# Last attention batch: probability transposes alternate between two PSUM banks, with new waits for each bank

A Trainium2 kernel in raw Bass, reviewed for correctness before it was run.

## The reference

~~~python
import numpy as np
import jax
import jax.numpy as jnp
def _softmax(x, axis=-1):
    return jax.nn.softmax(x, axis=axis)
def _gelu(x):
    return jax.nn.gelu(x, approximate=True)
def _silu(x):
    return jax.nn.silu(x)
def _sigmoid(x):
    return jax.nn.sigmoid(x)
def _layernorm(x, axis=-1, eps=1e-05):
    m = jnp.mean(x, axis=axis, keepdims=True)
    v = jnp.var(x, axis=axis, keepdims=True)
    return (x - m) / jnp.sqrt(v + eps)
def _scatter_add(tgt, idx, src, axis=0):
    return tgt.at[idx].add(src)
def _segment_sum(src, seg, n):
    return jax.ops.segment_sum(src, seg, n)
kernel_name = 'mk_flamingo_gated_d2_seqx_r4_b09ec0'
def setup_inputs(seed: int=0):
    np.random.seed(seed)
    _w = jnp.asarray
    def _rec_inputs():
        import jax
        import jax.numpy as jnp
        _rk = jax.random.key(seed)
        x = -0.0005146 + 1 * jax.random.normal(jax.random.fold_in(_rk, 1), (32, 256, 256), jnp.float32)
        _lenS = 256 - jax.random.randint(jax.random.fold_in(_rk, 7), (32,), 0, max(1, 256 // 4) + 1, jnp.int32)
        _lenS2 = 120 - jax.random.randint(jax.random.fold_in(_rk, 8), (32,), 0, max(1, 120 // 4) + 1, jnp.int32)
        _ctx_1024P = jax.random.normal(jax.random.fold_in(_rk, 11), (32, 16, 256), jnp.float32)
        _ctx_1024c = jax.random.dirichlet(jax.random.fold_in(_rk, 511), 0.3 * jnp.ones((16,), jnp.float32), (32, 120))
        _ctx_1024t = jnp.einsum('bsk,bkd->bsd', _ctx_1024c, _ctx_1024P)
        _ctx_1024t = _ctx_1024t * jax.lax.rsqrt(jnp.mean(jnp.square(_ctx_1024t)) + 1e-12) * 0.953939
        ctx_1024 = -0.000125008 + 0.999885 * (_ctx_1024t + 0.3 * jax.random.normal(jax.random.fold_in(_rk, 611), (32, 120, 256), jnp.float32))
        _validS = jnp.arange(256)[None, :] < _lenS[:, None]
        _validS2 = jnp.arange(120)[None, :] < _lenS2[:, None]
        _causal = jnp.tril(jnp.ones((256, 256), dtype=bool))
        mask_BxS2_bf1 = jnp.ones((32, 120), dtype=bool)
        _g = jax.random.normal(jax.random.fold_in(_rk, 9001), (2, 2), jnp.float32)
        _g = jnp.sign(_g) * jnp.maximum(jnp.abs(_g), 1.0) + (_g == 0) * 1.0
        g_xattn = _g[0]
        g_ffn = _g[1]
        return (x, ctx_1024, mask_BxS2_bf1, g_xattn, g_ffn)
    x, ctx_1024, mask_BxS2_bf1, g_xattn, g_ffn = _rec_inputs()
    def _L0_xattn_setup():
        import jax, jax.numpy as jnp
        import numpy as np
        H, DH = (8, 64)
        EPS = 1e-05
        def _ln(x, g, b):
            m = x.mean(-1, keepdims=True)
            v = ((x - m) ** 2).mean(-1, keepdims=True)
            return (x - m) / jnp.sqrt(v + EPS) * g + b
        key = jax.random.key(seed)
        ks = jax.random.split(key, 5)
        B, N, L, D = (4, 2048, 128, 256)
        inner = H * DH
        return {'x': jax.random.normal(ks[0], (B, N, D), jnp.float32), 'latents': jax.random.normal(ks[1], (B, L, D), jnp.float32), 'mask': jnp.ones((B, N), dtype=bool), 'g_x': jnp.ones((D,), jnp.float32), 'b_x': jnp.zeros((D,), jnp.float32), 'g_l': jnp.ones((D,), jnp.float32), 'b_l': jnp.zeros((D,), jnp.float32), 'w_q': jax.random.normal(ks[2], (D, inner), jnp.float32) * D ** (-0.5), 'w_kv': jax.random.normal(ks[3], (D, 2 * inner), jnp.float32) * D ** (-0.5), 'w_out': jax.random.normal(ks[4], (inner, D), jnp.float32) * inner ** (-0.5), 'g_o': jnp.ones((D,), jnp.float32), 'b_o': jnp.zeros((D,), jnp.float32)}
    _L0_xattn_all = _L0_xattn_setup()
    _L0_xattn_in = {k: v for k, v in _L0_xattn_all.items() if k in ('g_x', 'b_x', 'g_l', 'b_l', 'w_q', 'w_kv', 'w_out', 'g_o', 'b_o')}
    del _L0_xattn_all
    def _L0_ffn_setup():
        import jax, jax.numpy as jnp
        import numpy as np
        E = 8
        K = 2
        CAPACITY_FACTOR = 1.25
        key = jax.random.key(seed)
        ks = jax.random.split(key, 4)
        B, T, C, H = (8, 512, 256, 1024)
        x = jax.random.normal(ks[0], (B, T, C), jnp.float32)
        Wr = jax.random.normal(ks[1], (C, E), jnp.float32) * 0.02
        br = jnp.zeros((E,), jnp.float32)
        W1 = jax.random.normal(ks[2], (E, C, H), jnp.float32) * 0.02
        b1 = jnp.zeros((E, H), jnp.float32)
        W2 = jax.random.normal(ks[3], (E, H, C), jnp.float32) * 0.02
        b2 = jnp.zeros((E, C), jnp.float32)
        return {'x': x, 'Wr': Wr, 'br': br, 'W1': W1, 'b1': b1, 'W2': W2, 'b2': b2}
    _L0_ffn_all = _L0_ffn_setup()
    _L0_ffn_in = {k: v for k, v in _L0_ffn_all.items() if k in ('Wr', 'br', 'W1', 'b1', 'W2', 'b2')}
    del _L0_ffn_all
    def _L1_xattn_setup():
        import jax, jax.numpy as jnp
        import numpy as np
        DIM = 256
        NUM_HEADS = 16
        HEAD_DIM = DIM // NUM_HEADS
        B, L = (4, 1024)
        def _heads(x):
            Bb, Ll, _ = x.shape
            return x.reshape(Bb, Ll, NUM_HEADS, HEAD_DIM).transpose(0, 2, 1, 3)
        key = jax.random.key(seed)
        ks = jax.random.split(key, 11)
        s = 1.0 / np.sqrt(DIM)
        inp = {'q_seq': jax.random.normal(ks[0], (B, L, DIM), jnp.float32), 'k_seq': jax.random.normal(ks[1], (B, L, DIM), jnp.float32), 'v_seq': jax.random.normal(ks[2], (B, L, DIM), jnp.float32), 'Wq': jax.random.normal(ks[3], (DIM, DIM), jnp.float32) * s, 'bq': jax.random.normal(ks[4], (DIM,), jnp.float32) * s, 'Wk': jax.random.normal(ks[5], (DIM, DIM), jnp.float32) * s, 'bk': jax.random.normal(ks[6], (DIM,), jnp.float32) * s, 'Wv': jax.random.normal(ks[7], (DIM, DIM), jnp.float32) * s, 'bv': jax.random.normal(ks[8], (DIM,), jnp.float32) * s, 'Wo': jax.random.normal(ks[9], (DIM, DIM), jnp.float32) * s, 'bo': jax.random.normal(ks[10], (DIM,), jnp.float32) * s, 'extract_common': 1}
        return inp
    _L1_xattn_all = _L1_xattn_setup()
    _L1_xattn_in = {k: v for k, v in _L1_xattn_all.items() if k in ('Wq', 'bq', 'Wk', 'bk', 'Wv', 'bv', 'Wo', 'bo')}
    del _L1_xattn_all
    def _L1_ffn_setup():
        import jax, jax.numpy as jnp
        import numpy as np
        from jax import lax
        H = 256
        E = 8
        E_MLP = E - 4
        TOP_K = 2
        I = 128
        KC = 4
        SHARED_SCALE = 1.0
        key = jax.random.key(seed)
        ks = jax.random.split(key, 8)
        B, S = (4, 1024)
        s_h = 1.0 / np.sqrt(H)
        s_i = 1.0 / np.sqrt(I)
        return {'hidden_states': jax.random.normal(ks[0], (B, S, H), dtype=jnp.float32), 'Wr': jax.random.normal(ks[1], (H, E), dtype=jnp.float32) * s_h, 'router_bias': jnp.zeros((E,), dtype=jnp.float32), 'Wg': jax.random.normal(ks[2], (E_MLP, H, I), dtype=jnp.float32) * s_h, 'Wu': jax.random.normal(ks[3], (E_MLP, H, I), dtype=jnp.float32) * s_h, 'Wd': jax.random.normal(ks[4], (E_MLP, I, H), dtype=jnp.float32) * s_i, 'conv_w': jax.random.normal(ks[5], (KC, 1, H), dtype=jnp.float32) * (1.0 / np.sqrt(KC)), 'conv_b': jnp.zeros((H,), dtype=jnp.float32)}
    _L1_ffn_all = _L1_ffn_setup()
    _L1_ffn_in = {k: v for k, v in _L1_ffn_all.items() if k in ('Wr', 'router_bias', 'Wg', 'Wu', 'Wd', 'conv_w', 'conv_b')}
    del _L1_ffn_all
    return {'x': x, 'ctx_1024': ctx_1024, 'mask_BxS2_bf1': mask_BxS2_bf1, 'g_xattn': g_xattn, 'g_ffn': g_ffn, 'L0_xattn_g_x': _L0_xattn_in['g_x'], 'L0_xattn_b_x': _L0_xattn_in['b_x'], 'L0_xattn_g_l': _L0_xattn_in['g_l'], 'L0_xattn_b_l': _L0_xattn_in['b_l'], 'L0_xattn_w_q': _L0_xattn_in['w_q'], 'L0_xattn_w_kv': _L0_xattn_in['w_kv'], 'L0_xattn_w_out': _L0_xattn_in['w_out'], 'L0_xattn_g_o': _L0_xattn_in['g_o'], 'L0_xattn_b_o': _L0_xattn_in['b_o'], 'L0_ffn_Wr': _L0_ffn_in['Wr'], 'L0_ffn_br': _L0_ffn_in['br'], 'L0_ffn_W1': _L0_ffn_in['W1'], 'L0_ffn_b1': _L0_ffn_in['b1'], 'L0_ffn_W2': _L0_ffn_in['W2'], 'L0_ffn_b2': _L0_ffn_in['b2'], 'L1_xattn_Wq': _L1_xattn_in['Wq'], 'L1_xattn_bq': _L1_xattn_in['bq'], 'L1_xattn_Wk': _L1_xattn_in['Wk'], 'L1_xattn_bk': _L1_xattn_in['bk'], 'L1_xattn_Wv': _L1_xattn_in['Wv'], 'L1_xattn_bv': _L1_xattn_in['bv'], 'L1_xattn_Wo': _L1_xattn_in['Wo'], 'L1_xattn_bo': _L1_xattn_in['bo'], 'L1_ffn_Wr': _L1_ffn_in['Wr'], 'L1_ffn_router_bias': _L1_ffn_in['router_bias'], 'L1_ffn_Wg': _L1_ffn_in['Wg'], 'L1_ffn_Wu': _L1_ffn_in['Wu'], 'L1_ffn_Wd': _L1_ffn_in['Wd'], 'L1_ffn_conv_w': _L1_ffn_in['conv_w'], 'L1_ffn_conv_b': _L1_ffn_in['conv_b']}
def reference(x, ctx_1024, mask_BxS2_bf1, g_xattn, g_ffn, L0_xattn_g_x, L0_xattn_b_x, L0_xattn_g_l, L0_xattn_b_l, L0_xattn_w_q, L0_xattn_w_kv, L0_xattn_w_out, L0_xattn_g_o, L0_xattn_b_o, L0_ffn_Wr, L0_ffn_br, L0_ffn_W1, L0_ffn_b1, L0_ffn_W2, L0_ffn_b2, L1_xattn_Wq, L1_xattn_bq, L1_xattn_Wk, L1_xattn_bk, L1_xattn_Wv, L1_xattn_bv, L1_xattn_Wo, L1_xattn_bo, L1_ffn_Wr, L1_ffn_router_bias, L1_ffn_Wg, L1_ffn_Wu, L1_ffn_Wd, L1_ffn_conv_w, L1_ffn_conv_b):
    import jax
    import jax.numpy as jnp
    def _L0_xattn_ref(x, latents, mask, g_x, b_x, g_l, b_l, w_q, w_kv, w_out, g_o, b_o):
        import jax, jax.numpy as jnp
        import numpy as np
        H, DH = (8, 64)
        EPS = 1e-05
        def _ln(x, g, b):
            m = x.mean(-1, keepdims=True)
            v = ((x - m) ** 2).mean(-1, keepdims=True)
            return (x - m) / jnp.sqrt(v + EPS) * g + b
        B, Lq = (latents.shape[0], latents.shape[1])
        scale = DH ** (-0.5)
        xn = _ln(x, g_x, b_x)
        ln = _ln(latents, g_l, b_l)
        q = ln @ w_q
        kv_in = jnp.concatenate([xn, ln], axis=1)
        k, v = jnp.split(kv_in @ w_kv, 2, axis=-1)
        split = lambda t: t.reshape(t.shape[0], t.shape[1], H, DH).transpose(0, 2, 1, 3)
        q, k, v = (split(q) * scale, split(k), split(v))
        sim = jnp.einsum('bhid,bhjd->bhij', q, k)
        m = jnp.concatenate([mask, jnp.ones((B, Lq), dtype=bool)], axis=1)[:, None, None, :]
        sim = jnp.where(m, sim, -jnp.finfo(sim.dtype).max)
        attn = jax.nn.softmax(sim, axis=-1)
        out = jnp.einsum('bhij,bhjd->bhid', attn, v)
        out = out.transpose(0, 2, 1, 3).reshape(B, Lq, H * DH)
        return _ln(out @ w_out, g_o, b_o)
    def _L0_ffn_ref(x, Wr, br, W1, b1, W2, b2):
        import jax, jax.numpy as jnp
        import numpy as np
        E = 8
        K = 2
        CAPACITY_FACTOR = 1.25
        B, T, C = x.shape
        cap = max(1, int(T / E * CAPACITY_FACTOR))
        probs = jax.nn.softmax(x @ Wr + br, axis=-1)
        topk_p, topk_e = jax.lax.top_k(probs, K)
        e_flat = topk_e.reshape(B, T * K)
        p_flat = topk_p.reshape(B, T * K)
        oh = jax.nn.one_hot(e_flat, E, dtype=jnp.int32)
        pos_all = jnp.cumsum(oh, axis=1) - oh
        pos = jnp.take_along_axis(pos_all, e_flat[:, :, None], axis=2)[:, :, 0]
        keep = pos < cap
        b_idx = jnp.arange(B)[:, None]
        flat_idx = (e_flat * B + b_idx) * cap + jnp.minimum(pos, cap - 1)
        x_rep = jnp.broadcast_to(x[:, :, None, :], (B, T, K, C)).reshape(B, T * K, C)
        buf = jnp.zeros((E * B * cap, C), x.dtype).at[flat_idx.reshape(-1)].add((x_rep * keep[:, :, None].astype(x.dtype)).reshape(-1, C))
        buf = buf.reshape(E, B * cap, C)
        h = jax.nn.relu(jnp.einsum('enc,ech->enh', buf, W1) + b1[:, None, :])
        y = jnp.einsum('enh,ehc->enc', h, W2) + b2[:, None, :]
        y_tok = y.reshape(E * B * cap, C)[flat_idx.reshape(-1)].reshape(B, T * K, C)
        y_tok = y_tok * (p_flat * keep.astype(x.dtype))[:, :, None]
        return y_tok.reshape(B, T, K, C).sum(axis=2)
    def _L1_xattn_ref(q_seq, k_seq, v_seq, Wq, bq, Wk, bk, Wv, bv, Wo, bo, extract_common):
        import jax, jax.numpy as jnp
        import numpy as np
        DIM = 256
        NUM_HEADS = 16
        HEAD_DIM = DIM // NUM_HEADS
        B, L = (4, 1024)
        def _heads(x):
            Bb, Ll, _ = x.shape
            return x.reshape(Bb, Ll, NUM_HEADS, HEAD_DIM).transpose(0, 2, 1, 3)
        Q = _heads(q_seq @ Wq.T + bq)
        K = _heads(k_seq @ Wk.T + bk)
        V = _heads(v_seq @ Wv.T + bv)
        K_probs = jax.nn.softmax(K, axis=2)
        context = jnp.einsum('bhld,bhle->bhde', K_probs, V)
        attended = jnp.einsum('bhld,bhde->bhle', Q, context)
        if extract_common:
            target = attended
        else:
            target = V - attended
        Bb, _, Ll, _ = target.shape
        target = target.transpose(0, 2, 1, 3).reshape(Bb, Ll, DIM)
        return target @ Wo.T + bo
    def _L1_ffn_ref(hidden_states, Wr, router_bias, Wg, Wu, Wd, conv_w, conv_b):
        import jax, jax.numpy as jnp
        import numpy as np
        from jax import lax
        H = 256
        E = 8
        E_MLP = E - 4
        TOP_K = 2
        I = 128
        KC = 4
        SHARED_SCALE = 1.0
        B, S, Hd = hidden_states.shape
        T = B * S
        x = hidden_states.reshape(T, Hd)
        scores = jax.nn.sigmoid(x @ Wr)
        _, idx = lax.top_k(scores + router_bias, TOP_K)
        w = jnp.take_along_axis(scores, idx, axis=-1)
        w = w / (jnp.sum(w, axis=-1, keepdims=True) + 1e-09)
        cw = jnp.zeros((T, E), dtype=x.dtype).at[jnp.arange(T)[:, None], idx].add(w)
        g = jnp.einsum('th,ehi->tei', x, Wg)
        u = jnp.einsum('th,ehi->tei', x, Wu)
        hid = jax.nn.silu(g) * u
        mlp_out = jnp.einsum('tei,eih->teh', hid, Wd)
        routed = jnp.einsum('te,teh->th', cw[:, :E_MLP], mlp_out)
        routed = routed + cw[:, E_MLP:E_MLP + 1] * x
        routed = routed + cw[:, E_MLP + 2:E_MLP + 3] * x
        routed = routed + cw[:, E_MLP + 3:E_MLP + 4] * jax.nn.relu(x)
        routed = routed.reshape(B, S, Hd)
        shared = lax.conv_general_dilated(hidden_states, conv_w, window_strides=(1,), padding=[(KC - 1, 0)], dimension_numbers=('NHC', 'HIO', 'NHC'), feature_group_count=Hd) + conv_b
        return routed + SHARED_SCALE * shared
    x = x + jnp.tanh(g_xattn[0]) * _L0_xattn_ref(ctx_1024, _layernorm(x, axis=-1), mask_BxS2_bf1, L0_xattn_g_x, L0_xattn_b_x, L0_xattn_g_l, L0_xattn_b_l, L0_xattn_w_q, L0_xattn_w_kv, L0_xattn_w_out, L0_xattn_g_o, L0_xattn_b_o)
    x = x + jnp.tanh(g_ffn[0]) * _L0_ffn_ref(_layernorm(x, axis=-1), L0_ffn_Wr, L0_ffn_br, L0_ffn_W1, L0_ffn_b1, L0_ffn_W2, L0_ffn_b2)
    x = x + jnp.tanh(g_xattn[1]) * _L1_xattn_ref(_layernorm(x, axis=-1), ctx_1024, ctx_1024, L1_xattn_Wq, L1_xattn_bq, L1_xattn_Wk, L1_xattn_bk, L1_xattn_Wv, L1_xattn_bv, L1_xattn_Wo, L1_xattn_bo, 1)
    x = x + jnp.tanh(g_ffn[1]) * _L1_ffn_ref(_layernorm(x, axis=-1), L1_ffn_Wr, L1_ffn_router_bias, L1_ffn_Wg, L1_ffn_Wu, L1_ffn_Wd, L1_ffn_conv_w, L1_ffn_conv_b)
    return x
_drawn_inputs = setup_inputs
def setup_inputs(seed=0):
    import zlib
    import numpy as np
    out = dict(_drawn_inputs(seed))
    spreads = {'g_ffn': (-1.0, 0.2),
     'L0_xattn_g_x': (1.0, 0.2),
     'L0_xattn_b_x': (0.0, 0.1),
     'L0_xattn_g_l': (1.0, 0.2),
     'L0_xattn_b_l': (0.0, 0.1),
     'L0_xattn_g_o': (1.0, 0.2),
     'L0_xattn_b_o': (0.0, 0.1),
     'L0_ffn_br': (0.0, 0.328),
     'L0_ffn_b1': (0.0, 0.746),
     'L0_ffn_b2': (0.0, 0.448),
     'L1_ffn_router_bias': (0.0, 0.1),
     'L1_ffn_conv_b': (0.0, 0.1)}
    factors = {'L0_ffn_W1': 2.961, 'L1_xattn_bk': 8.0}
    for name, (base, spread) in spreads.items():
        noise = np.random.default_rng([zlib.crc32(name.encode()), seed]).standard_normal(out[name].shape)
        drawn = base * np.exp(spread * noise) if base else spread * noise
        out[name] = jnp.asarray(drawn.astype(out[name].dtype))
    for name, factor in factors.items():
        out[name] = (out[name] * factor).astype(out[name].dtype)
    return out
~~~

## The kernel before

This version passed the check below.

Parts that the change does not touch are left out, as marked.

~~~python
from contextlib import ExitStack
import numpy as np
import concourse.bass as bass
from concourse import mybir
F32 = mybir.dt.float32
F32R = mybir.dt.float32r
BF16 = mybir.dt.bfloat16
U8 = mybir.dt.uint8
U16 = mybir.dt.uint16
U32 = mybir.dt.uint32
ALU = mybir.AluOpType
ACT = mybir.ActivationFunctionType
AX = mybir.AxisListType
B, S, D = 32, 256, 256
C = 120
P = 128
KD = D // P
QT = S // P
H0, DH = 8, 64
INNER = H0 * DH
KI = INNER // P
NKV = C + S
EPS = 1e-5
E0, CAP = 8, max(1, int(S / 8 * 1.25))
SLOTS = B * CAP
HID = 1024
KH = HID // P
HD1 = 16
E1, EM = 8, 4
KC = 4
MASKED = 1e30
NOWHERE = 1 << 20
PASSES = ((0, 0), (0, 1), (1, 0))
# ... lines 34 to 46 left out
def split_product(nc, out, stationary, moving, tiles, start=True, stop=True):
# ... lines 48 to 51 left out
    return last
def keep_busy(nc, bank, stationary, moving, times):
    for _ in range(times):
        nc.tensor.matmul(bank, stationary, moving, start=True, stop=True)
# ... lines 56 to 65 left out
N_SOFT = 14
N_ROUTE = 11
def routing(nc, t, keep, ctx):
    def sb(name, shape, dt=F32):
        return ctx.enter_context(nc.sbuf_tensor("r_" + name, shape, dt))
    def sem(name):
        return ctx.enter_context(nc.semaphore("r_" + name))
# ... lines 73 to 111 left out
    sidx = sb("sidx", [P, 2, QT * 2], U32)
    ident, values, sent = keep["ident"], keep["bank"], keep["sent"]
    small_in, att_lo, mv1_ok, var1_ok, rs1_ok, y1_ok, xb_ok, x1_ok, stats2_ok, mv2_ok, var2_ok, rs2_ok, x2h_ok = (
        sem(s) for s in ("small_in", "att_lo", "mv1_ok", "var1_ok", "rs1_ok", "y1_ok", "xb_ok", "x1_ok", "stats2_ok",
# ... lines 116 to 119 left out
    def store(eng, b, p):
        eng.wait_ge(x1_ok, QT * (b + 1))
        eng.dma_start(t["x1"][bass.ds(b, 1)].rearrange("o (k p) d -> p (o k) d", p=P), x1[:, p]) \
            .then_inc(x1_out[p], 16)
    def rsqrt(eng, b, mean_var, mean_var_ok, n, v, v_ok, r, r_ok, scales, minus_mean=None, shift=None):
        per = len(scales) * (1 if shift is None else 2)
        of_r = 1 if shift is None else 2
        eng.wait_ge(mean_var_ok, n * (b + 1))
        by_itself(eng, waited)
        for lo, hi, rows, mul, add in scales:
            nc.gpsimd.tensor_scalar(v[0:rows, lo:hi], mean_var[0:rows, lo:hi, 1], mul, add,
                                    ALU.mult, ALU.add).then_inc(v_ok, 1)
            if shift is not None:
                nc.gpsimd.tensor_scalar(minus_mean[0:rows, lo:hi], mean_var[0:rows, lo:hi, 0], -1.0, 0.0,
                                        ALU.mult, ALU.add).then_inc(v_ok, 1)
        eng.wait_ge(v_ok, per * (b + 1))
        nc.gpsimd.tensor_tensor(r[:], v[:], minus_half[:, 0:v.shape[1]], ALU.pow).then_inc(r_ok, 1)
        if shift is not None:
# ... lines 138 to 161 left out
    def router_in(eng, b):
        eng.wait_ge(rT_ok, b + 1)
        at_least(eng, logit_ok, b)
        nc.scalar.activation(rT[:], values[:].rearrange("p (k s) -> p k s", k=KD), ACT.Copy) \
            .then_inc(rT_out, 1)
    def router_exp(eng, b):
# ... lines 168 to 256 left out
    def router_turn(eng, b, p):
        eng.wait_ge(x2h_ok, QT * (b + 1))
        if isinstance(b, int) and b == B - 1:
            eng.wait_ge(route, N_ROUTE * (b - 1) + 1)
        else:
            eng.wait_ge(att_lo, KI * (b + 1) + 2)
        for k in range(KD):
            for i in range(QT):
                last = nc.tensor.transpose(values[:, k * S + i * P:k * S + (i + 1) * P],
                                           x2h[:, p, i, k * P:(k + 1) * P], ident[:])
        last.then_inc(rT_ok, 1)
    def router_logits(eng, b):
# ... lines 269 to 271 left out
        for i in range(QT):
            for k in range(KD):
                last = nc.tensor.matmul(values[:, i * E0:(i + 1) * E0], rT[:, k, i * P:(i + 1) * P],
                                        wr[:, k], start=k == 0, stop=k == KD - 1)
        last.then_inc(logit_ok, 1)
    def router_count(eng, b):
# ... lines 278 to 280 left out
        for i in range(QT):
            for k in range(i + 1):
                last = nc.tensor.matmul(values[:, i * E0:(i + 1) * E0], tri[:, 0 if k == i else 1],
                                        ohs[:, k], start=k == 0, stop=k == i)
        last.then_inc(count_ok, 1)
# ... lines 286 to 296 left out
def attend(nc, t, keep):
    ctx = ExitStack()
    with ctx:
        def sb(name, shape, dt=F32):
            return ctx.enter_context(nc.sbuf_tensor(name, shape, dt))
        def pb(name, shape):
            return ctx.enter_context(nc.psum_tensor(name, shape, F32))
        sems = []
        def sem(name):
            sems.append(ctx.enter_context(nc.semaphore(name)))
            return sems[-1]
        r = keep["routing"]
        ident, values, tri, iota_e, slot0, br, wr, tgate, minus_half, y1, xb, x1, mv1 = (r[n] for n in (
# ... lines 310 to 345 left out
        rden = sb("a_rden", [P, 4, 2])
        prob = sb("a_prob", [P, 4, 2, NKV])
        probT = sb("a_probT", [P, 2, 2, 3, S])
        att2 = sb("a_att2", [P, 2, KI, S], F32R)
        zeros = sb("a_zeros", [P, QT * D])
        stage_q = prob[:].rearrange("p s a n -> p (s a n)")[:, 0:KD * INNER].rearrange("p (k n) -> p k n", k=KD)
        stage_o = x1[:].rearrange("p a k d -> p (a k) d")
        stats1 = sb("a_stats1", [P, QT, 6])
        score = [pb(f"a_score{i}", [P, 512]) for i in range(4)]
        turned = pb("a_turned", [P, 512])
        work = [pb(f"a_work{i}", [P, 512]) for i in range(2)]
        SCORE_AT = tuple((u % 2 * 2, u % 2 * 2 + 1) for u in range(8))
        w_in = [sem(f"a_w_in{i}") for i in range(4)]
# ... lines 359 to 361 left out
        const_g = sem("a_const_g")
        waited = sem("a_waited")
        gate_ok = sem("a_gate_ok")
        zero_ok = sem("a_zero_ok")
        zeroed = sem("a_zeroed")
        xn_in = [sem(f"a_xn_in{i}") for i in range(2)]
        cn_in = [sem(f"a_cn_in{i}") for i in range(2)]
        xr_in = [sem(f"a_xr_in{i}") for i in range(2)]
        stats_ok, mv_ok, var_ok, rs_ok, xh_ok = (sem("a_" + s) for s in
                                                 ("stats_ok", "mv_ok", "var_ok", "rs_ok", "xh_ok"))
        xT_ok, cT_ok, kvx_ok, kvc_ok = (sem("a_" + s) for s in ("xT_ok", "cT_ok", "kvx_ok", "kvc_ok"))
        kvin_hi, kvin_lo = sem("a_kvin_hi"), sem("a_kvin_lo")
        k_made, k_hi, q_made, q_hi, v_made, v_ok = (sem("a_" + s) for s in (
            "k_made", "k_hi", "q_made", "q_hi", "v_made", "v_ok"))
        mrow_ok, rden_ok = sem("a_mrow_ok"), sem("a_rden_ok")
        score_ok, nmax_ok, exp_ok, norm_ok, turned_ok, prob_ok = (
            [sem(f"a_{s}{a}") for a in range(2)] for s in ("score_ok", "nmax_ok", "exp_ok", "norm_ok", "turned_ok",
                                                "prob_ok"))
        pv_made, att_hi = (sem("a_" + s) for s in ("pv_made", "att_hi"))
        out_ok, stats1_ok = (sem("a_" + s) for s in ("out_ok", "stats1_ok"))
        NG = 2 * KI
        VALUE_ROWS = ((0, C, C + P), (1, C + P, NKV), (2, 0, C))
        N_CLEAR = E0 * SLOTS // (P * 10)
        LAST = 3
        turned_keys = turned[:, 0:3 * P].rearrange("p (j q) -> p j q", j=3)
        def live(b, last=B):
            return not isinstance(b, int) or 0 <= b < last
        def here(b):
            return live(b, B - 1)
        def routed(b):
            return live(b, B - 2)
        ctx.callback(zero_semaphores, nc, sems)
        block = ctx.enter_context(nc.Block())
        def all_steps(eng, step):
            for s in range(B + LAST):
                step(s, s % 2)
        @block.sync
        def _(eng):
            def load(b, p):
                at_least(eng, xh_ok, 3 * (b - 1))
                eng.dma_start(xn[:, p], t["x"][bass.ds(b, 1)].rearrange("o (k p) d -> p (o k) d", p=P)) \
                    .then_inc(xn_in[p], 16)
                if not (isinstance(b, int) and b == 0):
                    eng.dma_start(cn[0:C, p], t["ctx"][bass.ds(b, 1)].rearrange("o c d -> c (o d)")) \
                        .then_inc(cn_in[p], 16)
            load(0, 0)
            eng.dma_start(stage_q, t["w_q"].rearrange("(k p) n -> p k n", p=P)).then_inc(w_in[0], 16)
            for n in range(2):
                eng.dma_start(stage_kv[:, :, n * INNER:(n + 1) * INNER],
# ... lines 411 to 510 left out
        def _(eng):
# ... lines 512 to 515 left out
            eng.wait_ge(w_in[0], 16)
            nc.scalar.activation(wq[:, 0], stage_q, ACT.Copy).then_inc(w_high, 1)
            eng.wait_ge(w_in[1], 16)
            nc.scalar.activation(wkv[:, 0, :, 0:INNER], stage_kv[:, :, 0:INNER], ACT.Copy).then_inc(w_high, 1)
            eng.wait_ge(first_in, 16 * N_FIRST)
            def standardise(b, p):
# ... lines 522 to 529 left out
            def affine_x(b):
                eng.wait_ge(xT_ok, b + 1)
                at_least(eng, kvin_lo, 2 * b - 1)
                for k in range(KD):
                    nc.scalar.activation(kvin[:, k, C:NKV], work[0][:, k * S:(k + 1) * S], ACT.Identity,
                                         bias=aff[:, 1, k:k + 1], scale=aff[:, 0, k:k + 1]).then_inc(kvx_ok, 1)
            def affine_c(b):
# ... lines 537 to 541 left out
            def kvin_high(b, p, part):
                lo, hi, made = ((C, NKV, kvx_ok), (0, C, kvc_ok))[part]
                eng.wait_ge(made, KD * (b + 1))
                at_least(eng, k_made, KI * (b - 1))
                at_least(eng, q_made, 2 * (b - 1))
                at_least(eng, v_made, 3 * (b - 1))
                nc.scalar.activation(kvin2[:, p, 0, :, lo:hi], kvin[:, :, lo:hi], ACT.Copy).then_inc(kvin_hi, 1)
            def k_high(b, p, m):
                eng.wait_ge(k_made, KI * b + m + 1)
                for a in range(2):
                    at_least(eng, score_ok[a], NG * (b - 1))
                nc.scalar.activation(kT[:, p, m], work[0][:, 0:NKV], ACT.Copy).then_inc(k_hi, 1)
            def q_high(b, p, i):
                eng.wait_ge(q_made, 2 * b + 2 - i)
                for a in range(2):
                    at_least(eng, score_ok[a], NG * (b - 1))
                nc.scalar.activation(qT[:, p, 2 * i:2 * i + 2], work[1][:].rearrange("p (m s) -> p m s", m=2),
                                     ACT.Copy, scale=DH ** -0.5).then_inc(q_hi, 1)
            def v_out(b, p, j):
                eng.wait_ge(v_made, 3 * b + 3 - j)
                at_least(eng, pv_made, KI * (b - 1))
                rows = C if j == 2 else P
                nc.scalar.activation(vo[0:rows, p, j].rearrange("p m a d -> p (m a d)"),
                                     work[0 if j == 0 else 1][0:rows], ACT.Copy).then_inc(v_ok, 1)
            def exps(b, u, a):
                eng.wait_ge(nmax_ok[a], NG * b + u + 1)
                nc.scalar.activation(prob[:, u % 4, a], prob[:, u % 4, a], ACT.Exp,
                                     bias=nmax[:, u % 4, a:a + 1], scale=-1.0,
                                     accum_out=den[:, u % 4, a:a + 1]).then_inc(exp_ok[a], 1)
            def turned_out(b, u, a):
                eng.wait_ge(turned_ok[a], NG * b + u + 1)
                at_least(eng, pv_made, KI * b + u // 2 - 1)
                nc.scalar.activation(probT[:, u // 2 % 2, a, :, u % 2 * P:(u % 2 + 1) * P], turned_keys, ACT.Copy) \
                    .then_inc(prob_ok[a], 1)
            def att_high(b, m):
                eng.wait_ge(pv_made, KI * b + m + 1)
                at_least(eng, out_ok, b)
                nc.scalar.activation(att2[:, 0, m], values[:, 0:S], ACT.Copy).then_inc(att_hi, 1)
            def w1_higher(n):
                eng.wait_ge(keep["w1_loaded"], 16 * KD)
                nc.scalar.activation(keep["w1"][:, 0, n], stage_kv[:, n], ACT.Copy).then_inc(keep["w_high"], 1)
            def step(s, p):
                q = 1 - p
                if isinstance(s, int) and s == 2:
                    eng.wait_ge(small_in, 16 * N_SMALL)
                    nc.scalar.activation(tgate[:], gate[:], ACT.Tanh).then_inc(gate_ok, 1)
                if isinstance(s, int) and s == 3:
                    eng.wait_ge(w_in[3], 16)
                    nc.scalar.activation(wo[:, 0], stage_o, ACT.Copy).then_inc(w_high, 1)
                if live(s - 2):
                    k_high(s - 2, p, 3)
                if live(s - 3):
                    att_high(s - 3, 3)
                if live(s - 2):
                    v_out(s - 2, p, 1)
                    turned_out(s - 2, 1, 0)
                if live(s - 1):
# ... lines 599 to 617 left out
                if isinstance(s, int) and s == 0:
                    eng.wait_ge(w_in[2], 16)
                    nc.scalar.activation(wkv[:, 0, :, INNER:], stage_kv[:, :, INNER:], ACT.Copy).then_inc(w_high, 1)
                if live(s - 2):
                    turned_out(s - 2, 4, 0)
# ... lines 623 to 670 left out
        def _(eng):
# ... lines 672 to 682 left out
            def kvin_low(b, p, part):
                lo, hi = ((C, NKV), (0, C))[part]
                eng.wait_ge(kvin_hi, 2 * b + part + 1)
                nc.vector.tensor_tensor(kvin2[:, p, 1, :, lo:hi], kvin[:, :, lo:hi],
                                        kvin2[:, p, 0, :, lo:hi].bitcast(F32), ALU.subtract).then_inc(kvin_lo, 1)
            def mask_line(b, p):
                if isinstance(b, int) and b == 0:
                    eng.wait_ge(mask_in, 16)
                for a in range(2):
                    at_least(eng, nmax_ok[a], NG * (b - 1))
                nc.vector.tensor_scalar(mask_row[:, p, 0:C], mask_u8[:, bass.ds(b, 1)].rearrange("p o c -> p (o c)"),
                                        -1.0, MASKED, ALU.add, ALU.mult).then_inc(mrow_ok, 1)
            def row_max(b, p, u, a):
                at_least(eng, turned_ok[a], NG * b + u - 3)
                if u == 0:
                    eng.wait_ge(mrow_ok, b + 1)
                eng.wait_ge(score_ok[a], NG * b + u + 1)
                by_itself(eng, waited)
                nc.vector.tensor_tensor_reduce(prob[:, u % 4, a], score[SCORE_AT[u][a]][:, 0:NKV], mask_row[:, p],
                                               -1.0, 3.0e38, ALU.add, ALU.min,
                                               nmax[:, u % 4, a:a + 1]).then_inc(nmax_ok[a], 1)
            def over_sum(b, u):
                for a in range(2):
                    eng.wait_ge(exp_ok[a], NG * b + u + 1)
                nc.vector.reciprocal(rden[:, u % 4], den[:, u % 4]).then_inc(rden_ok, 1)
            def normalise(b, u, a):
                eng.wait_ge(rden_ok, NG * b + u + 1)
                nc.vector.tensor_scalar(prob[:, u % 4, a], prob[:, u % 4, a], rden[:, u % 4, a:a + 1], None, ALU.mult) \
                    .then_inc(norm_ok[a], 1)
            def turned_out(b, u, a):
                eng.wait_ge(turned_ok[a], NG * b + u + 1)
                at_least(eng, pv_made, KI * b + u // 2 - 1)
                nc.vector.tensor_copy(probT[:, u // 2 % 2, a, :, u % 2 * P:(u % 2 + 1) * P], turned_keys) \
                    .then_inc(prob_ok[a], 1)
            def att_low(b, m):
                eng.wait_ge(att_hi, KI * b + m + 1)
                nc.vector.tensor_tensor(att2[:, 1, m], values[:, 0:S], att2[:, 0, m].bitcast(F32),
                                        ALU.subtract).then_inc(att_lo, 1)
            def out_stat(b):
                eng.wait_ge(out_ok, b + 1)
                for k in range(QT):
                    nc.vector.bn_stats(stats1[:, k], work[1][:, k * D:(k + 1) * D]).then_inc(stats1_ok, 1)
                eng.wait_ge(stats1_ok, QT * (b + 1))
                by_itself(eng, waited)
                for k in range(QT):
                    nc.vector.bn_aggr(mv1[:, k], stats1[:, k]).then_inc(mv1_ok, 1)
            def out_centre(b):
                eng.wait_ge(mv1_ok, QT * (b + 1))
                for k in range(QT):
                    nc.vector.scalar_tensor_tensor(y1[:, k], work[1][:, k * D:(k + 1) * D], mv1[:, k, 0:1], go[:],
                                                   ALU.subtract, ALU.mult).then_inc(y1_ok, 1)
            def w1_lower(n):
                eng.wait_ge(keep["w_high"], n + 1)
                nc.vector.tensor_tensor(keep["w1"][:, 1, n], stage_kv[:, n], keep["w1"][:, 0, n].bitcast(F32),
                                        ALU.subtract).then_inc(keep["w_low"], 1)
            def weights_lower(n, both, whole):
                eng.wait_ge(w_high, n + 1)
                nc.vector.tensor_tensor(both[:, 1], whole, both[:, 0].bitcast(F32), ALU.subtract) \
                    .then_inc(w_low, 1)
            nc.vector.memset(turned[:], 0.0).then_inc(const_ok, 1)
            nc.vector.memset(mask_row[:, :, C:NKV], 0.0).then_inc(const_ok, 1)
            def step(s, p):
# ... lines 745 to 863 left out
            all_steps(eng, step)
        @block.tensor
        def _(eng):
            def turn_x(b):
                eng.wait_ge(xh_ok, 3 * (b + 1))
                at_least(eng, k_hi, KI * (b - 1) + 3)
                for k in range(KD):
                    for i in range(QT):
                        last = nc.tensor.transpose(work[0][:, k * S + i * P:k * S + (i + 1) * P],
                                                   xh[:, i, k * P:(k + 1) * P], ident[:])
                last.then_inc(xT_ok, 1)
            def turn_c(b):
                eng.wait_ge(xh_ok, 3 * (b + 1))
                at_least(eng, att_lo, KI * (b - 2) + 3)
                for k in range(KD):
                    last = nc.tensor.transpose(values[:, k * C:(k + 1) * C],
                                               xh[0:C, 2, k * P:(k + 1) * P], ident[0:C, 0:C])
                last.then_inc(cT_ok, 1)
            def project_k(b, p, m):
                if m == 0:
                    eng.wait_ge(kvin_lo, 2 * (b + 1))
                    at_least(eng, v_ok, 3 * b)
                elif m == 3:
                    eng.wait_ge(k_hi, KI * b + 3)
                    if not (isinstance(b, int) and b >= B - 1):
                        eng.wait_ge(kvx_ok, KD * (b + 2))
                else:
                    eng.wait_ge(k_hi, KI * b + m)
                cols = slice(m * P, (m + 1) * P)
                split_product(nc, work[0][:, 0:NKV], lambda a, k: wkv[:, a, k, cols],
                              lambda a, k: kvin2[:, p, a, k, :], KD).then_inc(k_made, 1)
            def project_q(b, p, i):
                if i == 1:
                    eng.wait_ge(kvin_lo, 2 * (b + 1) - 1)
                    at_least(eng, y1_ok, QT * (b - 1))
                    at_least(eng, v_ok, 3 * b - 1)
                else:
                    eng.wait_ge(q_hi, 2 * b + 1)
                for m in range(2):
                    cols = slice((2 * i + m) * P, (2 * i + m + 1) * P)
                    last = split_product(nc, work[1][:, m * S:(m + 1) * S], lambda a, k: wq[:, a, k, cols],
                                         lambda a, k: kvin2[:, p, a, k, C:NKV], KD)
                last.then_inc(q_made, 1)
            def project_v(b, p, j):
                if j == 2:
                    eng.wait_ge(q_hi, 2 * b + 2)
                    eng.wait_ge(kvin_lo, 2 * (b + 1))
                elif j == 1:
                    eng.wait_ge(v_ok, 3 * b + 1)
                else:
                    eng.wait_ge(k_hi, KI * b + 4)
                if isinstance(b, int) and b == 0:
                    eng.wait_ge(w_low, 3)
                _, lo, hi = VALUE_ROWS[j]
                split_product(nc, work[0 if j == 0 else 1][0:hi - lo, :], lambda a, k: kvin2[:, p, a, k, lo:hi],
                              lambda a, k: wkv[:, a, k, INNER:], KD).then_inc(v_made, 1)
            def scores(b, p, u):
                m, i = u // 2, u % 2
                if i == 0:
                    eng.wait_ge(k_hi, KI * b + m + 1)
                    eng.wait_ge(q_hi, 2 * (b + 1))
                for a in range(2):
                    at_least(eng, nmax_ok[a], NG * b + u - 1)
                for a in range(2):
                    rows = slice(64 * a, 64 * a + 64)
                    nc.tensor.matmul(score[SCORE_AT[u][a]][:, 0:NKV], qT[rows, p, m, i * P:(i + 1) * P],
                                     kT[rows, p, m], start=True, stop=True).then_inc(score_ok[a], 1)
            BUSY = {(3, 1): 7, (4, 0): 18, (4, 1): 2, (5, 0): 5, (5, 1): 2, (6, 1): 4, (7, 0): 4, (7, 1): 4}
            def turn_prob(b, u, a):
                if b == B - 1 and (u, a) in BUSY:
                    eng.wait_ge(v_ok, 3 * B)
                    keep_busy(nc, work[0][:, 0:P], ident[:], ident[:], BUSY[u, a])
                eng.wait_ge(norm_ok[a], NG * b + u + 1)
                at_least(eng, prob_ok[1 - a], NG * b + u + a)
                for j, lo, hi in VALUE_ROWS:
                    last = nc.tensor.transpose(turned[0:hi - lo, j * P:(j + 1) * P], prob[:, u % 4, a, lo:hi],
                                               ident[:])
                last.then_inc(turned_ok[a], 1)
            def times_v(b, p, m):
                for a in range(2):
                    eng.wait_ge(prob_ok[a], NG * b + 2 * m + 2)
                if m == 0:
                    eng.wait_ge(v_ok, 3 * (b + 1))
                    at_least(eng, route, N_ROUTE * (b - 2) + 1)
                    if isinstance(b, int) and b == 0:
                        eng.wait_ge(kvc_ok, KD * 2)
                    if isinstance(b, int) and b == 1:
                        eng.wait_ge(att_lo, KI)
                elif m == 1:
                    eng.wait_ge(att_lo, KI * b + 1)
                elif m == 2:
                    eng.wait_ge(att_lo, KI * b + 2)
                    at_least(eng, soft, N_SOFT * (b - 1) + 1)
                else:
                    eng.wait_ge(att_lo, KI * b + 3)
                    if not (isinstance(b, int) and b >= B - 2):
                        eng.wait_ge(kvc_ok, KD * (b + 3))
                for j, lo, hi in VALUE_ROWS:
                    for a in range(2):
                        last = nc.tensor.matmul(values[64 * a:64 * a + 64, 0:S], vo[0:hi - lo, p, j, m, a],
                                                probT[0:hi - lo, m % 2, a, j], start=j == 0, stop=j == 2)
                last.then_inc(pv_made, 1)
            def output(b):
                if isinstance(b, int) and b == 0:
                    eng.wait_ge(w_low, 4)
                if isinstance(b, int) and b == B - 1:
                    eng.wait_ge(y1_ok, QT * b)
                else:
                    eng.wait_ge(v_ok, 3 * b + 5)
                eng.wait_ge(att_lo, KI * b + 3)
                for i in range(QT):
                    for k in range(KI):
                        if i == 0 and k == KI - 1:
                            eng.wait_ge(att_lo, KI * (b + 1))
                        last = split_product(nc, work[1][:, i * D:(i + 1) * D],
                                             lambda a, _: att2[:, a, k, i * P:(i + 1) * P],
                                             lambda a, _: wo[:, a, k], 1, start=k == 0, stop=k == KI - 1)
# ... lines 981 to 1063 left out
            all_steps(eng, step)
            keep_busy(nc, work[0][:, 0:P], ident[:], ident[:], 8)
N_FIRST = 5
N_SMALL = 9
N_CONST = 5
CH = 2 * P
NC = SLOTS // CH
PIECES = 4
FIRST_ROWS_DONE = (E0 - 1) * NC + 1
LATE = (("WqT", KD * D), ("WkT", KD * D), ("WvT", KD * D), ("WoT", KD * D),
        ("Wg", EM * KD * P), ("Wu", EM * KD * P), ("Wd", EM * D), ("Wr1", KD * E1))
LATE_AT = {name: sum(size for _, size in LATE[:n]) for n, (name, _) in enumerate(LATE)}
LATE_SIZE = sum(size for _, size in LATE)
SPLIT_SIZE = 2 * EM * KD * P
def experts(nc, t, keep):
    ctx = ExitStack()
    with ctx:
        def sb(name, shape, dt=F32):
            return ctx.enter_context(nc.sbuf_tensor(name, shape, dt))
        def pb(name, shape):
            return ctx.enter_context(nc.psum_tensor(name, shape, F32))
        sems = []
        def sem(name):
            sems.append(ctx.enter_context(nc.semaphore(name)))
            return sems[-1]
        w1_in = keep["w1_in"]
        w2_in = keep["w2_in"]
# ... lines 1091 to 1098 left out
        y = sb("e_y", [P, 2, 2, D])
        turned = pb("e_turned", [P, KD * CH])
        first = pb("e_first", [P, 4, 512])
        second = [pb(f"e_second{i}", [P, 2, D]) for i in range(2)]
# ... lines 1103 to 1112 left out
        def late_piece(n):
            cols = slice(n * SPLIT_SIZE // PIECES, (n + 1) * SPLIT_SIZE // PIECES)
            return late[:, LATE_AT["Wg"]:][:, cols], late2[:, 0, cols], late2[:, 1, cols]
        def piece(p, n, plane):
            if n < 2:
                return w1_in[:, n], w1[p][:, plane, n]
            half = slice((n - 2) * KH // 2, (n - 1) * KH // 2)
            return w2_in[:, half], w2[:, p, plane, half]
        def rounds(eng, step):
            def pair(e0, last):
                for p in range(2):
                    for c in range(NC):
                        step((e0 + p) * NC + c, e0 + p, p, c, (p * NC + c) % 2,
                             NC * (1 - p) + NC - 1 - c if last else NC)
            for e0 in range(0, E0, 2):
                pair(e0, e0 == E0 - 2)
# ... lines 1129 to 1131 left out
        def _(eng):
            def load_piece(e, n):
                at_least(eng, w_low, PIECES * (e - 1) + n + 1)
                if n < 2:
                    src = t["W1"][bass.ds(e, 1), n * P:(n + 1) * P].rearrange("o p h -> p (o h)")
                else:
                    rows_of = slice((n - 2) * HID // 2, (n - 1) * HID // 2)
                    src = t["W2"][bass.ds(e, 1), rows_of].rearrange("o (k p) d -> p (o k) d", p=P)
# ... lines 1140 to 1151 left out
            for name, size in LATE:
                dst = late[:, LATE_AT[name]:LATE_AT[name] + size]
                if name in ("Wg", "Wu"):
                    src = t[name].rearrange("e (k p) i -> p (e k) i", p=P)
                    dst = dst.rearrange("p (n i) -> p n i", i=P)
                elif name == "Wd":
                    src, dst = t[name].rearrange("e p d -> p e d"), dst.rearrange("p (e d) -> p e d", e=EM)
                else:
                    src = t[name].rearrange("(k p) d -> p k d", p=P)
                    dst = dst.rearrange("p (k d) -> p k d", k=KD)
# ... lines 1162 to 1192 left out
        def _(eng):
            def split(e, p, n):
                eng.wait_ge(w_in[n], 16 * (e + 1 if n >= KD else e))
                if n == 0:
                    at_least(eng, second_ok, NC * (e - 1))
                src, dst = piece(p, n, 0)
                nc.scalar.activation(dst, src, ACT.Copy).then_inc(w_high, 1)
            def rows_higher(g, q):
                eng.wait_ge(turned_ok, g + 1)
                at_least(eng, first_ok, 4 * (g - 1))
                nc.scalar.activation(rowsT[:, q, 0], turned[:], ACT.Copy).then_inc(rows_high, 1)
            def relu(g, e, j):
                eng.wait_ge(first_ok, 4 * g + j + 1)
# ... lines 1206 to 1221 left out
            def step(g, e, p, c, q, left):
# ... lines 1223 to 1231 left out
                elif c < PIECES:
                    eng.wait_ge(late_in, 16 * len(LATE))
                    nc.scalar.activation(late_piece(c)[1], late_piece(c)[0], ACT.Copy).then_inc(late_high, 1)
            rounds(eng, step)
        @block.vector
# ... lines 1237 to 1351 left out
N_SMALL_F = 9
def opening(nc, t, keep, ctx):
    def sb(name, shape, dt=F32):
        return ctx.enter_context(nc.sbuf_tensor("o_" + name, shape, dt))
    def sem(name):
        return ctx.enter_context(nc.semaphore("o_" + name))
# ... lines 1358 to 1452 left out
def finish(nc, t, keep):
    ctx = ExitStack()
    with ctx:
        def sb(name, shape, dt=F32):
            return ctx.enter_context(nc.sbuf_tensor(name, shape, dt))
        def pb(name, shape):
            return ctx.enter_context(nc.psum_tensor(name, shape, F32))
        sems = []
        def sem(name):
            sems.append(ctx.enter_context(nc.semaphore(name)))
# ... lines 1463 to 1536 left out
        N_ROUTE = 16
        N_OWN = 4
        N_CV = KD * (KC - 1)
        LAST = 5
# ... lines 1541 to 1636 left out
        def _(eng):
# ... lines 1638 to 1683 left out
            def keys_turned(b):
                eng.wait_ge(kT_made, b + 1)
                at_least(eng, cx_made, b)
                nc.scalar.activation(kp[:], bank_c[0:C, 0:D], ACT.Copy).then_inc(kp_ok, 1)
            def x4_padded(b):
                eng.wait_ge(x4T_low, b + 1)
# ... lines 1690 to 1746 left out
        def _(eng):
# ... lines 1748 to 1765 left out
            def values_out(b):
                eng.wait_ge(v_made, b + 1)
                at_least(eng, cx_made, b)
                nc.vector.tensor_tensor(v[:], bank_c[0:C, 0:D], bv[0:C], ALU.add).then_inc(v_ok, 1)
            def close(b, p):
                eng.wait_ge(total_ok[1], b + 1)
# ... lines 1772 to 1899 left out
        def _(eng):
# ... lines 1901 to 1936 left out
            def keys(b):
                eng.wait_ge(cT_ok, b + 1)
                eng.wait_ge(v_ok, b + 1)
                for m in range(KD):
                    last = product(bank_c[:, m * C:(m + 1) * C], lambda k: weight("WkT", k, m), lambda k: cT[:, k], KD)
# ... lines 1942 to 2040 left out
def build(nc, t):
    with ExitStack() as ctx:
        keep = {
            "weight": ctx.enter_context(nc.sbuf_tensor("keep_weight", [P, B, QT * 2], F32)),
            "row": ctx.enter_context(nc.sbuf_tensor("keep_row", [P, B, QT * 2], U32)),
            "gate": ctx.enter_context(nc.sbuf_tensor("keep_gate", [P, 4], F32)),
            "sent": [ctx.enter_context(nc.semaphore(f"sent{i}")) for i in range(2)],
            "picked_in": [ctx.enter_context(nc.semaphore(f"picked_in{i}")) for i in range(2)],
            "late_in": ctx.enter_context(nc.semaphore("late_in")),
            "late_high": ctx.enter_context(nc.semaphore("late_high")),
            "late_low": ctx.enter_context(nc.semaphore("late_low")),
        }
        keep["bank"] = ctx.enter_context(nc.psum_tensor("keep_bank", [P, 512], F32))
        keep["w2_in"] = ctx.enter_context(nc.sbuf_tensor("w2_in", [P, KH, D], F32))
        keep["ident"] = ctx.enter_context(nc.sbuf_tensor("keep_ident", [P, P], F32))
        keep["w1"] = ctx.enter_context(nc.sbuf_tensor("keep_w1", [P, 2, KD, HID], F32R))
        keep["b1"] = ctx.enter_context(nc.sbuf_tensor("keep_b1", [P, KH, E0], F32))
        keep["b2"] = ctx.enter_context(nc.sbuf_tensor("keep_b2", [P, E0, D], F32))
        keep["rows"] = ctx.enter_context(nc.sbuf_tensor("keep_rows", [P, 2, 2, D], F32))
        for name in ("w_high", "w_low", "biases_in"):
            keep[name] = ctx.enter_context(nc.semaphore("e_" + name))
        keep["rows_in"] = [ctx.enter_context(nc.semaphore(f"e_rows_in{i}")) for i in range(2)]
        keep["w2_loaded"] = [ctx.enter_context(nc.semaphore(f"e_w2_in{i}")) for i in range(2)]
        keep["w1_in"] = ctx.enter_context(nc.sbuf_tensor("w1_in", [P, KD, HID], F32))
        keep["w1_loaded"] = ctx.enter_context(nc.semaphore("w1_loaded"))
# ... lines 2066 to 2068 left out
        keep["late"] = ctx.enter_context(nc.sbuf_tensor("late", [P, LATE_SIZE], F32))
        keep["late2"] = ctx.enter_context(nc.sbuf_tensor("late2", [P, 2, SPLIT_SIZE], F32R))
        experts(nc, t, keep)
        finish(nc, t, keep)
def constants():
# ... lines 2074 to 2083 left out
    return {
        "ident": eye, "headrow": headrow, "firstrow": firstrow, "tri": tri, "heads1": heads1,
        "iota_e": np.tile(np.arange(E0, dtype=np.float32), (P, 1)),
        "slot0": np.tile(slot0.astype(np.float32), (P, 1, 1)),
    }
NAMES = {
# ... lines 2090 to 2099 left out
TURNED = {"WqT": "L1_xattn_Wq", "WkT": "L1_xattn_Wk", "WvT": "L1_xattn_Wv", "WoT": "L1_xattn_Wo"}
# ... lines 2101 to 2111 left out
def kernel(**inputs):
# ... lines 2113 to 2116 left out
    t = {n: nc.dram_tensor(n, a.shape, mybir.dt.from_np(a.dtype), kind="ExternalInput").ap()
         for n, a in arrays.items()}
    t["out"] = nc.dram_tensor("out", (B, S, D), F32, kind="ExternalOutput").ap()
    t["x1"] = nc.dram_tensor("x1", (B, S, D), F32, kind="Internal").ap()
    t["slots"] = nc.dram_tensor("slots", (E0 * SLOTS, D), F32, kind="Internal").ap()
    t["answers"] = nc.dram_tensor("answers", (E0 * SLOTS, D), F32, kind="Internal").ap()
# ... lines 2123 to 2126 left out
~~~

## The change

In the last batch no key projection or input transpose needs the `work[0]` bank any more. The probability transposes of the second head of each pair therefore go to `work[0]` from `u` = 2 on, while the first head keeps `turned`. Each head then waits only for the evacuation of its own previous transpose, not for the other head's. TensorE can transpose one head while VectorE or ScalarE copies out the other, which shortens the tail of the attention phase.

~~~diff
--- before.py
+++ after.py
@@ -382,9 +382,11 @@
         NG = 2 * KI
         VALUE_ROWS = ((0, C, C + P), (1, C + P, NKV), (2, 0, C))
         N_CLEAR = E0 * SLOTS // (P * 10)
         LAST = 3
-        turned_keys = turned[:, 0:3 * P].rearrange("p (j q) -> p j q", j=3)
+        def turned_keys(b, u, a):
+            bank = work[0] if b == B - 1 and u > 1 and a == 1 else turned
+            return bank[:, 0:3 * P].rearrange("p (j q) -> p j q", j=3)
         def live(b, last=B):
             return not isinstance(b, int) or 0 <= b < last
         def here(b):
             return live(b, B - 1)
@@ -570,9 +572,9 @@
                                      accum_out=den[:, u % 4, a:a + 1]).then_inc(exp_ok[a], 1)
             def turned_out(b, u, a):
                 eng.wait_ge(turned_ok[a], NG * b + u + 1)
                 at_least(eng, pv_made, KI * b + u // 2 - 1)
-                nc.scalar.activation(probT[:, u // 2 % 2, a, :, u % 2 * P:(u % 2 + 1) * P], turned_keys, ACT.Copy) \
+                nc.scalar.activation(probT[:, u // 2 % 2, a, :, u % 2 * P:(u % 2 + 1) * P], turned_keys(b, u, a), ACT.Copy) \
                     .then_inc(prob_ok[a], 1)
             def att_high(b, m):
                 eng.wait_ge(pv_made, KI * b + m + 1)
                 at_least(eng, out_ok, b)
@@ -711,9 +713,9 @@
                     .then_inc(norm_ok[a], 1)
             def turned_out(b, u, a):
                 eng.wait_ge(turned_ok[a], NG * b + u + 1)
                 at_least(eng, pv_made, KI * b + u // 2 - 1)
-                nc.vector.tensor_copy(probT[:, u // 2 % 2, a, :, u % 2 * P:(u % 2 + 1) * P], turned_keys) \
+                nc.vector.tensor_copy(probT[:, u // 2 % 2, a, :, u % 2 * P:(u % 2 + 1) * P], turned_keys(b, u, a)) \
                     .then_inc(prob_ok[a], 1)
             def att_low(b, m):
                 eng.wait_ge(att_hi, KI * b + m + 1)
                 nc.vector.tensor_tensor(att2[:, 1, m], values[:, 0:S], att2[:, 0, m].bitcast(F32),
@@ -933,11 +935,16 @@
                 if b == B - 1 and (u, a) in BUSY:
                     eng.wait_ge(v_ok, 3 * B)
                     keep_busy(nc, work[0][:, 0:P], ident[:], ident[:], BUSY[u, a])
                 eng.wait_ge(norm_ok[a], NG * b + u + 1)
-                at_least(eng, prob_ok[1 - a], NG * b + u + a)
+                if b == B - 1 and u == 2 and a == 1:
+                    eng.wait_ge(v_ok, 3 * B)
+                elif b == B - 1 and u > 2:
+                    eng.wait_ge(prob_ok[a], NG * b + u)
+                else:
+                    at_least(eng, prob_ok[1 - a], NG * b + u + a)
                 for j, lo, hi in VALUE_ROWS:
-                    last = nc.tensor.transpose(turned[0:hi - lo, j * P:(j + 1) * P], prob[:, u % 4, a, lo:hi],
+                    last = nc.tensor.transpose(turned_keys(b, u, a)[0:hi - lo, j], prob[:, u % 4, a, lo:hi],
                                                ident[:])
                 last.then_inc(turned_ok[a], 1)
             def times_v(b, p, m):
                 for a in range(2):
~~~

## The check

The check is the build for the chip, then a run in the instruction-level simulator with its race detector on. The run must end, and the outputs must be finite and agree with the reference within bounds. The ways it can end:

A. it passes
B. a data race: two accesses to the same memory (SBUF, PSUM or DRAM) that nothing orders, a PSUM bank conflict among them
C. a semaphore race: a wait that different increments can meet, or an increment or clear that is not ordered with a wait and can change what the wait sees
D. deadlock or hang: instructions wait on each other for ever, whether the build finds the cycle, the simulator stops, or the run times out
E. NaN or inf turns up in an output or on the way
F. wrong values: finite, but they differ from the reference by more than the check allows
G. a read of memory that was never written or still holds another tile's data, or an access out of bounds
H. the build refuses the kernel: no space, an operand or instruction that the hardware rules do not allow, or a check of the builder such as low-precision accumulation
I. the chip stops the program with an error

## The review, before the run

**Bank selection.** `turned_keys(b, u, a)` is called by the transpose and by both versions of `turned_out`. Writer and reader therefore agree on the bank for every `(b, u, a)`. `s` comes from a Python `range`, so `b == B - 1` is decided at build time. The view is `[P, 3, P]`, and `[0:hi - lo, j]` gives the same rows and 128 columns as before. It uses 384 of 512 fp32 columns, so it stays in one bank.

**Uninitialised rows.** For `j` = 2 only 120 rows are transposed, but `turned_out` copies 128. `turned` has a memset for this and `work[0]` has none. `project_v(b, p, 0)` writes `work[0][0:128, :]` in full, so rows 120–127 hold finite data. `times_v` reads `probT[0:hi - lo, ...]` and never uses them. Safe.

**Transpose against evacuation, bank `turned`.** (2,0) takes the `else` branch and waits for `prob_ok[1]` at NG·b+2, so the copy of (1,1) is done. (3,0) and later wait for `prob_ok[0]` at NG·b+u, the copy of (u−1,0). Correct.

**Transpose against evacuation, bank `work[0]`.** (2,1) waits for `v_ok` at 3·B, so the last `v_out` has left the bank. (3,1) and later wait for `prob_ok[1]` at NG·b+u, the copy of (u−1,1). Correct for the transposes themselves.

**The other writer of `work[0]`.** `turn_prob` begins, for the last batch, with `keep_busy(nc, work[0][:, 0:P], ident[:], ident[:], BUSY[u, a])`. Its only guard is `eng.wait_ge(v_ok, 3 * B)`. That was enough while `v_out` was the bank's last reader. Now columns 0:128 of `work[0]` are the `j` = 0 block of a live transpose. The new waits on `prob_ok` come after the dummy matmuls.

With numbers:
- (7,0): `BUSY` gives 4 matmuls. The previous tenant of `work[0]` is transpose (6,1), read by `turned_out(b, 6, 1)`, which raises `prob_ok[1]` to NG·b+7. `v_ok` was already met at (2,1), so this guard holds nothing back.
- `times_v(b, p, 2)` asks only for NG·b+6, and `times_v(b, p, 3)` for NG·b+8 comes after (7,1). No visible TensorE wait covers NG·b+7 before these matmuls.
- (5,0): 5 matmuls against the copy of (4,1). This needs `prob_ok[1]` at NG·b+5, and `times_v` waits only on even counts.
- (3,1) against the copy of (2,1) and (5,1) against the copy of (4,1): the `prob_ok` wait of the turn of (u,0) in between is on `prob_ok[0]`, which is the other head, though another wait may cover these two.
- (4,0) and (6,1) may be covered if `times_v` 1 or 2 stands just before them.

So TensorE can write `work[0][:, 0:P]` while VectorE reads it, with no semaphore between. The Trainium skill's PSUM page says such accesses to one bank and quadrant are not arbitrated and raise a collision. If the matmuls land first, the copy takes an identity product instead of probabilities.

Could the unseen `step` order close this? A TensorE wait that covers the copy would have to stand at each of these places. `norm_ok` cannot serve for its own turn, because it is waited on after `keep_busy`. The old `prob_ok[1 - a]` wait also came after it. The bursts stand where TensorE had nothing else to do, so such a wait at every one is unlikely.

**Hang.** A `v_ok` wait at 3·B now stands at (2,1) too, ahead of the one at (3,1). It needs `project_v(…, 0)` and its `v_out` to come earlier. `v_out(s - 2, p, 1)` stands at the head of ScalarE's step, and `times_v` 0 needs the same count. This is probably fine, though the order is not shown.

**Final burst.** The 8 matmuls after `all_steps` follow `times_v` 3, which waits for NG·b+8 on both heads. Safe.

**Semaphore counts.** Increments of `turned_ok` and `prob_ok` are unchanged, one per `(u, a)`. Numerics are unchanged where the ordering holds.

Least trust: `keep_busy` into `work[0]` inside `turn_prob`, at (7,0) and (5,0) above all.

A 4%, B 86%, C 1%, D 3%, E 1%, F 3%, G 1%, H 1%, I 0%.

Forecast: B

## The result

The version failed with a data race.

~~~text
PsumBankConflict: PSUM bank conflict (core 0): DVE READ(a_work0) and the earlier PE WRITE(a_work0) both use PSUM bank 6, partitions 0-31, and nothing orders them: the earlier instruction is PE instruction #6184 and engine DVE is only synchronized with PE instructions through #6169. Two engines may not access one 2048-byte PSUM bank within the same 32-partition quadrant at the same time, reads included and whether or not their bytes overlap (here partitions 0-127 on PE and 0-127 on DVE): the bank is one single-ported RAM per partition and the hardware does not arbitrate. On trn2 the NEFF runs to completion and NRT reports TRAINIUM_NC_ERROR_TYPE_PSUM_COLLISION (NRT_EXEC_COMPLETED_WITH_ERR, code 1004), a colliding read can return corrupted data and a colliding Activation or DVE write is mostly dropped; measured for every pairing of a PE write, an Activation read or write and a DVE read or write in one block, clean across quadrants and across banks. Order the two with a semaphore wait, or put them on different banks. (neuron-cc's scheduler fences such pairs, in a pass concourse does not run; Tile serializes the accesses to each PSUM bank.)
Prior Instruction I-23050 :  PE Matmult out=[dt.float32@a_work0_set:[[512, 128], [1, 128]]] in=[dt.float32@keep_ident_set:[[128, 128], [1, 128]], dt.float32@keep_ident_set:[[128, 128], [1, 128]]] start_tensor_calc=True stop_tensor_calc=True tile_size=(128, 128) tile_position=(0, 0) 
Current Instruction I-13700 : DVE TensorCopy wait:S[a_pv_made]>=124 out=[dt.float32@a_probT_set+2432:[[3072, 128], [256, 3], [1, 128]]] in=[dt.float32@a_work0_set:[[512, 128], [1, 384]]]  update:S[a_prob_ok1]++1
~~~

## The repair

A later version passed the same check. Against the failing version:

~~~diff
--- before.py
+++ after.py
@@ -927,20 +927,20 @@
                 for a in range(2):
                     at_least(eng, nmax_ok[a], NG * b + u - 1)
                 for a in range(2):
                     rows = slice(64 * a, 64 * a + 64)
                     nc.tensor.matmul(score[SCORE_AT[u][a]][:, 0:NKV], qT[rows, p, m, i * P:(i + 1) * P],
                                      kT[rows, p, m], start=True, stop=True).then_inc(score_ok[a], 1)
             BUSY = {(3, 1): 7, (4, 0): 18, (4, 1): 2, (5, 0): 5, (5, 1): 2, (6, 1): 4, (7, 0): 4, (7, 1): 4}
             def turn_prob(b, u, a):
                 if b == B - 1 and (u, a) in BUSY:
-                    eng.wait_ge(v_ok, 3 * B)
-                    keep_busy(nc, work[0][:, 0:P], ident[:], ident[:], BUSY[u, a])
+                    eng.wait_ge(y1_ok, QT * b)
+                    keep_busy(nc, work[1][:, 0:P], ident[:], ident[:], BUSY[u, a])
                 eng.wait_ge(norm_ok[a], NG * b + u + 1)
                 if b == B - 1 and u == 2 and a == 1:
                     eng.wait_ge(v_ok, 3 * B)
                 elif b == B - 1 and u > 2:
                     eng.wait_ge(prob_ok[a], NG * b + u)
                 else:
                     at_least(eng, prob_ok[1 - a], NG * b + u + a)
                 for j, lo, hi in VALUE_ROWS:
                     last = nc.tensor.transpose(turned_keys(b, u, a)[0:hi - lo, j], prob[:, u % 4, a, lo:hi],
~~~

## Why

**The fault.** `turn_prob` opens, in the last batch, with `keep_busy(nc, work[0][:, 0:P], ident[:], ident[:], BUSY[u, a])`. Its only guard is `eng.wait_ge(v_ok, 3 * B)`. The change made `work[0]` the bank for second-head transposes through `bank = work[0] if b == B - 1 and u > 1 and a == 1 else turned`. The bank thus gained a new reader, `turned_out(b, u, 1)`, which signals on `prob_ok[1]`. The dummy matmuls still wait only for the old reader, `v_out`.

**Which copy.** The message gives `a_probT_set+2432`. A row of `probT` is 2·2·3·256 elements, so 2432 = 1536 + 768 + 128: `u // 2 % 2` = 1, `a` = 1, `u % 2` = 1. That leaves `u` = 3 or 7. The wait `S[a_pv_made]>=124` equals `KI * b + u // 2 - 1` at `b` = 31 for `u` = 3 but not for `u` = 7. The reader is the VectorE copy of (3,1), which raises `prob_ok[1]` to 8·31 + 4 = 252.

**Which matmul.** Both operands are `keep_ident` and the output is 128 columns of `a_work0`, so it is a `keep_busy` matmul. The copy waited for `turned_ok[1]` of (3,1), which orders everything TensorE did up to those transposes, including (3,1)'s own burst. The conflicting burst therefore comes later in TensorE code.

It also comes before `times_v(b, p, 1)` and before the transposes of (4,1), since both wait for `prob_ok[1]` at 252. If the turns run in ascending order, it is the burst of (4,0) or (4,1). #6184 is 15 past #6169, which would suit the 18 matmuls of (4,0). The step order is left out, so this is not settled.

At that point TensorE has seen `prob_ok[1]` only up to 251, from the turn of (3,1). The `norm_ok` and `prob_ok` waits of the current turn stand after the burst. The simulator met the matmul before the copy; in that order columns 0:128 are overwritten before the `j` = 0 block is copied out.

**The repair.** `keep_busy(nc, work[1][:, 0:P], ...)` takes every burst inside `turn_prob` out of the bank that holds live transposes. The new guard `eng.wait_ge(y1_ok, QT * b)` belongs with it. `work[1]` was last filled by `output(B - 2)` and read by `out_stat` and `out_centre`, and `v_ok` says nothing of those reads. `y1_ok` at `QT * b` = 62 means `out_centre` of batch 30 has finished.

Earlier `v_out` reads of `work[1]` are covered too, because `output(B - 2)` itself waited for `v_ok` at `3 * b + 5`. The next tenant is `output(B - 1)`. It waits inside for `att_lo` at `KI * (b + 1)`, which needs `times_v` 3 and hence every turn first, so the bursts precede it on the same engine.

This cures the fault: the shared use is gone and the new bank's previous reader is waited for. The guard belongs with the bank: no wait in the lines shown is seen to cover the reads by `out_centre` before the first bursts (the new bank with the old guard was not run). The selector, the `prob_ok[a]` waits and the closing 8 matmuls into `work[0]` are unchanged, and they passed.

By the lines shown, moving the old burst below the `prob_ok` waits would not cover every burst: at a turn of head 0 with `u` > 2, the wait is on `prob_ok[0]` (not run).

## On a chip

Yes, where the two accesses overlap in time. The Trainium skill's PSUM page says that a TensorE write and a VectorE read of one bank and quadrant are not arbitrated: the run ends with a collision error (status 1004) and the read mostly returns wrong data. By the code, even without an overlap in time, a burst that lands before the copy leaves an identity product in place of the `j` = 0 probabilities.

## The review in hindsight

The review found the cause and chose the right letter. The deciding step was to look for writers of `work[0]` beyond the lines that the diff changes, and to see that the guard on `keep_busy` named the bank's former reader.

Its ranking did not name the place that was reported, though one reported conflict does not show the other places to be safe. It put (7,0) and (5,0) first and said that "(4,0) and (6,1) may be covered if `times_v` 1 or 2 stands just before them". The conflict was on the copy of (3,1), which is the one that a burst at (4,0) endangers. It also left out (4,1), whose two matmuls precede its own wait for the same copy, and likewise (7,1). Both could have been listed from `BUSY` and the new `prob_ok[a]` wait. Whether `times_v` 1 stands before (4,0) depends on lines that are left out, so the hedge itself was fair.

## What to carry to other kernels

When a PSUM bank gets a new tenant, list every instruction that writes that bank, including dummy matmuls whose result nobody uses, and check that each waits for the new reader and not only the former one. A wait placed after a write in the same engine's code does not protect that write. When filler work moves to another bank, its guard or an earlier wait of its engine must cover the earlier readers of that bank. Decoding the output offset and the wait value of a conflict message can identify the exact trip.
